# Third sweep reworked: neighbour rows scaled on the Scalar engine, pairwise sums on the Vector engine, b2 added by GpSimd, and a rescheduled finish

A Trainium2 kernel in raw Bass, reviewed for correctness before it was run.

## The reference

~~~python
import numpy as np
import jax
import jax.numpy as jnp
def _softmax(x, axis=-1):
    return jax.nn.softmax(x, axis=axis)
def _gelu(x):
    return jax.nn.gelu(x, approximate=True)
def _silu(x):
    return jax.nn.silu(x)
def _sigmoid(x):
    return jax.nn.sigmoid(x)
def _layernorm(x, axis=-1, eps=1e-05):
    m = jnp.mean(x, axis=axis, keepdims=True)
    v = jnp.var(x, axis=axis, keepdims=True)
    return (x - m) / jnp.sqrt(v + eps)
def _scatter_add(tgt, idx, src, axis=0):
    return tgt.at[idx].add(src)
def _segment_sum(src, seg, n):
    return jax.ops.segment_sum(src, seg, n)
kernel_name = 'mk_adj_preln_d2_adj_r2_510ff8'
def setup_inputs(seed: int=0):
    np.random.seed(seed)
    _w = jnp.asarray
    def _rec_inputs():
        import jax
        import jax.numpy as jnp
        _gk = jax.random.key(seed)
        x = -0.000929 + 1 * jax.random.normal(jax.random.fold_in(_gk, 1), (4096, 128), jnp.float32)
        _a = jax.random.bernoulli(jax.random.fold_in(_gk, 2), 0.00390625, (4096, 4096))
        _a = jnp.logical_or(_a, jnp.eye(4096, dtype=bool))
        _af = _a.astype(jnp.float32)
        _af = _af * jax.random.uniform(jax.random.fold_in(_gk, 3), (4096, 4096), jnp.float32, 0.05, 1)
        adj = _af
        return (x, adj)
    x, adj = _rec_inputs()
    def _L0_gnn_setup():
        import jax, jax.numpy as jnp
        import numpy as np
        N = 4096
        H = 128
        key = jax.random.key(seed)
        k_x, k_A, k_W = jax.random.split(key, 3)
        x = jax.random.normal(k_x, (N, H), dtype=jnp.float32)
        A = jax.random.uniform(k_A, (N, N), dtype=jnp.float32)
        alpha = jnp.array([0.5], dtype=jnp.float32)
        bound = 1.0 / np.sqrt(H)
        W = jax.random.uniform(k_W, (H, H), dtype=jnp.float32, minval=-bound, maxval=bound)
        b = jnp.zeros((H,), dtype=jnp.float32)
        t = jnp.zeros((1,), dtype=jnp.float32)
        return {'t': t, 'x': x, 'A': A, 'alpha': alpha, 'W': W, 'b': b}
    _L0_gnn_all = _L0_gnn_setup()
    _L0_gnn_in = {k: v for k, v in _L0_gnn_all.items() if k in ('t', 'alpha', 'W', 'b')}
    del _L0_gnn_all
    def _L1_gnn_setup():
        import jax, jax.numpy as jnp
        import numpy as np
        def _lap_mul(A, x):
            d = 1.0 / jnp.sqrt(jnp.sum(A, axis=-1))
            return d[:, None] * (A @ (d[:, None] * x))
        key = jax.random.key(seed)
        k1, k2, k3, k4, k5, k6 = jax.random.split(key, 6)
        N, D_IN, D_OUT = (2048, 128, 128)
        x = jax.random.normal(k1, (N, D_IN), dtype=jnp.float32)
        A = jax.random.uniform(k2, (N, N), dtype=jnp.float32)
        s1 = 1.0 / np.sqrt(D_IN)
        W1 = jax.random.uniform(k3, (D_IN, D_OUT), minval=-s1, maxval=s1, dtype=jnp.float32)
        b1 = jax.random.uniform(k4, (D_OUT,), minval=-s1, maxval=s1, dtype=jnp.float32)
        W2 = jax.random.uniform(k5, (D_IN, D_OUT), minval=-s1, maxval=s1, dtype=jnp.float32)
        b2 = jax.random.uniform(k6, (D_OUT,), minval=-s1, maxval=s1, dtype=jnp.float32)
        return {'x': x, 'A': A, 'W1': W1, 'b1': b1, 'W2': W2, 'b2': b2, 'sigma': 1, 'k': 4}
    _L1_gnn_all = _L1_gnn_setup()
    _L1_gnn_in = {k: v for k, v in _L1_gnn_all.items() if k in ('W1', 'b1', 'W2', 'b2')}
    del _L1_gnn_all
    return {'x': x, 'adj': adj, 'L0_gnn_t': _L0_gnn_in['t'], 'L0_gnn_alpha': _L0_gnn_in['alpha'], 'L0_gnn_W': _L0_gnn_in['W'], 'L0_gnn_b': _L0_gnn_in['b'], 'L1_gnn_W1': _L1_gnn_in['W1'], 'L1_gnn_b1': _L1_gnn_in['b1'], 'L1_gnn_W2': _L1_gnn_in['W2'], 'L1_gnn_b2': _L1_gnn_in['b2']}
def reference(x, adj, L0_gnn_t, L0_gnn_alpha, L0_gnn_W, L0_gnn_b, L1_gnn_W1, L1_gnn_b1, L1_gnn_W2, L1_gnn_b2):
    import jax
    import jax.numpy as jnp
    def _L0_gnn_ref(t, x, A, alpha, W, b):
        import jax, jax.numpy as jnp
        import numpy as np
        N = 4096
        H = 128
        a = alpha[0]
        A_prime = a * A
        diag = jnp.diagonal(A_prime) + (1.0 - a)
        A_prime = A_prime.at[jnp.arange(N), jnp.arange(N)].set(diag)
        out_degree = A_prime.sum(axis=1)
        inv_deg = jnp.where(out_degree == 0.0, 0.0, 1.0 / out_degree)
        x = inv_deg[:, None] * A_prime @ x
        x = x @ W.T + b
        return jax.nn.relu(x)
    def _L1_gnn_ref(x, A, W1, b1, W2, b2, sigma, k):
        import jax, jax.numpy as jnp
        import numpy as np
        def _lap_mul(A, x):
            d = 1.0 / jnp.sqrt(jnp.sum(A, axis=-1))
            return d[:, None] * (A @ (d[:, None] * x))
        z = _lap_mul(A, x) @ W1 + b1
        z = jax.nn.leaky_relu(z, negative_slope=0.1)
        sq = jnp.sum(z * z, axis=-1)
        d2 = sq[:, None] + sq[None, :] - 2.0 * (z @ z.T)
        d2 = jnp.maximum(d2, 0.0)
        S = jnp.sqrt(d2 + 1e-10)
        S = jnp.exp(-S / (2.0 * sigma))
        order = jnp.argsort(-S, axis=-1)
        ranks = jnp.argsort(order, axis=-1)
        S = jnp.where(ranks < k, S, 0.0)
        A2 = S + A
        out = _lap_mul(A2, x) @ W2 + b2
        return out
    h = jnp.maximum(_layernorm(x, axis=-1), 0.0)
    x = x + _L0_gnn_ref(L0_gnn_t, h, adj, L0_gnn_alpha, L0_gnn_W, L0_gnn_b)
    h = jnp.maximum(_layernorm(x, axis=-1), 0.0)
    x = x + _L1_gnn_ref(h, adj, L1_gnn_W1, L1_gnn_b1, L1_gnn_W2, L1_gnn_b2, 1, 4)
    return x
_drawn_inputs = setup_inputs
def setup_inputs(seed=0):
    import zlib
    import numpy as np
    out = dict(_drawn_inputs(seed))
    spreads = {'L0_gnn_b': (0.0, 0.1)}
    factors = {'L1_gnn_b1': 2.767}
    for name, (base, spread) in spreads.items():
        noise = np.random.default_rng([zlib.crc32(name.encode()), seed]).standard_normal(out[name].shape)
        drawn = base * np.exp(spread * noise) if base else spread * noise
        out[name] = jnp.asarray(drawn.astype(out[name].dtype))
    for name, factor in factors.items():
        out[name] = (out[name] * factor).astype(out[name].dtype)
    return out
~~~

## The kernel before

This version passed the check below.

Parts that the change does not touch are left out, as marked.

~~~python
from contextlib import ExitStack
import concourse.bass as bass
from concourse import mybir
F32 = mybir.dt.float32
F32R = mybir.dt.float32r
U32 = mybir.dt.uint32
ALU = mybir.AluOpType
ACT = mybir.ActivationFunctionType
AX = mybir.AxisListType
P = 128
CHUNK = 512
K = CHUNK // P
SLOTS = 4
NEAR = 4
TOP = 8
LN_EPS = 1e-5
SIM_EPS = 1e-10
LEAK = 0.1
DMA = 16
def graph_layers(nc, x_d, at_d, alpha_d, wt_d, b_d, w1_d, b1_d, w2_d, b2_d, ident_d, out_d, u_d):
    N, H = x_d.shape
    TILES = N // P
    CHUNKS = N // CHUNK
    GROUPS = TILES // K
    LAPS = GROUPS // SLOTS
    SWEEP = CHUNKS * GROUPS
    PAIRS = CHUNKS // 2
# ... lines 28 to 31 left out
    with ExitStack() as ctx:
        def sb(name, shape, dt=F32):
            return ctx.enter_context(nc.sbuf_tensor(name, shape, dt))
        def sem(name):
            return ctx.enter_context(nc.semaphore(name))
# ... lines 37 to 79 left out
        idx8 = sb("idx8", [P, K, TOP], U32)
        dist_in = sb("dist_in", [P, K, NEAR])
        dist = sb("dist", [P, K, NEAR])
        sim_sum = sb("sim_sum", [P, K])
        sim_deg = sb("sim_deg", [P, K])
        idx_now = sb("idx_now", [P, 2, K * NEAR], U32)
        KB = 1024
        arena = sb("arena", [P, 112 * KB // 4])
        arena_at = nc.sbuf_base - 112 * KB
        def region(name, offset, shape, dt=F32):
            return nc.alloc_sbuf_tensor_at(name, shape, dt, offset=arena_at + offset * KB)
        h_t = region("h_t", 32, [P, N])
        acc = region("acc", 48, [P, K, CHUNK])
        feat_a = region("feat_a", 64, [P, TILES, P])
        feat_b = [region(f"feat_b_{x}", o, [P, TILES, P], F32R) for x, o in (("hi", 0), ("lo", 16))]
        a_parts2 = [region(f"a2_{x}", o, [P, 2, K, CHUNK], F32R) for x, o in (("hi", 80), ("lo", 96))]
        z_hi = region("z_hi", 32, [P, N], F32R)
        z_lo = region("z_lo", 48, [P, N], F32R)
        z_norm = region("z_norm", 64, [P, N], F32R)
        rows = region("rows", 0, [P, 2, N])
        feat_c = [region(f"feat_c_{x}", o, [P, TILES, P], F32R) for x, o in (("hi", 80), ("lo", 96))]
        a_parts3 = [region(f"a3_{x}", o, [P, 2, K, CHUNK], F32R) for x, o in (("hi", 0), ("lo", 16))]
        gathered = region("gathered", 32, [P, 2, K * NEAR, P])
        y_all = region("y_all", 48, [P, N])
        near_sum = region("near_sum", 64, [P, K, P])
        x1_b2 = region("x1_b2", 66, [P, K, P])
        out_sb = region("out_sb", 68, [P, 2, K, P])
        psum = ctx.enter_context(nc.psum_tensor("psum", [P, 8, CHUNK], F32))
        BANK_W, BANK_DEG, BANK_T, BANK_Q = 2, 3, 4, 5
        BANK_PAIRS = 4
        ps_w = psum[:, BANK_W, :].rearrange("p (k f) -> p k f", k=K)
        ps_deg = psum[:, BANK_DEG, 0:K]
        ps_t = psum[:, BANK_T, :]
        ps_q = psum[:, BANK_Q, :]
        x_in = sem("x_in")
        small_in = [sem(f"small_in{i}") for i in range(8)]
        load_done = [sem(f"load_done{s}") for s in range(SLOTS)]
        pe_groups = sem("pe_groups")
# ... lines 118 to 151 left out
        pair_free = sem("pair_free")
        row_ready = sem("row_ready")
        row_free = sem("row_free")
        dist_wanted = sem("dist_wanted")
        dist_ready = sem("dist_ready")
        sim_ready = sem("sim_ready")
        deg2_wanted = sem("deg2_wanted")
        feat_ready = sem("feat_ready")
        feat_c_ready = sem("feat_c_ready")
        u_stored = sem("u_stored")
        idx_ready = sem("idx_ready")
        rows_in = [sem(f"rows_in{s}") for s in range(2)]
        near_ready = sem("near_ready")
        stored = [sem(f"stored{s}") for s in range(2)]
        def free_at_first(eng, *whats):
            for what in whats:
                eng.sem_inc(what, 1)
        EARLY = 2
        at_tiles = at_d.rearrange("c g p (k n) -> g k p c n", k=K)
        def tiles(t, c):
            return t[:, bass.ds(c * K, K)] if not isinstance(c, int) else t[:, c * K:(c + 1) * K]
        def tile_at(t, i):
            return t[:, bass.ds(i, 1)] if not isinstance(i, int) else t[:, i:i + 1]
        def cols(t, c):
            return t[:, bass.ds(c * CHUNK, CHUNK)] if not isinstance(c, int) else t[:, c * CHUNK:(c + 1) * CHUNK]
        def over_features(v):
            return v.unsqueeze(2).to_broadcast([P, K, P])
        def over_tiles(v):
            return v.unsqueeze(1).to_broadcast([P, K, P])
        def wait_apart(eng, what, value):
            eng.wait_ge(what, value)
            eng.sem_inc(unread, 1)
        def tiles_of(d, c):
            return tiles(d, c)
        def early_tile(k):
            return ring[:, SLOTS // 2 + k // 2, (k % 2) * EARLY:(k % 2 + 1) * EARLY, :]
        def arrived(eng, sweep, c, g):
            before = sweep * CHUNKS * LAPS - (EARLY * LAPS if sweep == 2 else 0)
            eng.wait_ge(load_done[g % SLOTS], (c * LAPS + (g // SLOTS + 1 + before)) * DMA)
        def split_count(sweep, c, g):
            return c * GROUPS + (g + 1 + ((sweep - 1) * SWEEP - (EARLY * GROUPS if sweep == 2 else 0)))
        block = ctx.enter_context(nc.Block())
        @block.sync
        def _(sp):
            for g in range(GROUPS):
                sp.dma_start(x_sb[:, g * K:(g + 1) * K, :], x_tiles[:, g * K:(g + 1) * K, :]).then_inc(x_in, DMA)
            def load(sweep, c, g):
                n = c * GROUPS + g + (sweep * SWEEP - (EARLY * GROUPS if sweep == 2 else 0))
# ... lines 200 to 205 left out
                sp.dma_start(ring[:, g % SLOTS].rearrange("p k n -> p (k n)"),
                             at_d[c, g]).then_inc(load_done[g % SLOTS], DMA)
            for sweep in range(2):
                for g in range(GROUPS):
                    load(sweep, 0, g)
                with sp.Fori(1, CHUNKS) as c:
                    for g in range(GROUPS):
                        load(sweep, c, g)
            def load_tiles(i, first):
                for k in range(K):
                    if not first:
                        sp.wait_ge(tile_used, i * K + k + 1 - K)
                    sp.dma_start(early_tile(k), at_tiles[i, k][:, 0:EARLY, :]).then_inc(tile_in[k], DMA)
            sp.wait_ge(dve_groups, 2 * SWEEP)
            load_tiles(0, True)
# ... lines 221 to 230 left out
        def _(pe):
            def transposes(g):
# ... lines 233 to 237 left out
                last.then_inc(ht_psum, 1)
            def stream(sweep, c, par, feat, between):
                first = isinstance(c, int) and c == 0
                for g in range(GROUPS):
# ... lines 242 to 249 left out
                    if between is not None:
                        between(g)
            def stream_parts(sweep, c, par, feat, a_parts, between):
                for g in range(GROUPS):
                    if sweep == 1 and isinstance(c, int) and c == 0:
# ... lines 255 to 269 left out
                    if between is not None:
                        between(g)
            def weights(n, rhs):
                pe.wait_ge(w_used, n + 1)
                for k in range(K):
                    last = nc.tensor.matmul(ps_w[:, k, :], prod_t[:, k * P:(k + 1) * P], rhs[:, :], start=True, stop=True)
                return last
            def finish1(c, g):
                if g == 1:
                    pe.wait_ge(y1_ready, c + 1)
                    weights(c, wt)
                    for k in range(K):
                        last = nc.tensor.matmul(ps_deg[:, k:k + 1], deg_part[:, k * P:(k + 1) * P], ones[:, 0:1], start=True, stop=True)
                    last.then_inc(w_ready, 1)
            def finish2(c, g):
                if g == 0:
                    pe.wait_ge(y_ready, c + 1)
                    weights(c + CHUNKS, w1).then_inc(w_ready, 1)
                if g == 3:
                    pe.wait_ge(z_ready, c + 1)
                    pe.wait_ge(z_done, c + 1)
                    for k in range(K):
                        last = nc.tensor.transpose(ps_t[:, k * P:(k + 1) * P], norm[:, k, :], ident[:, :])
                    last.then_inc(zt_psum, 1)
                if g == 5:
                    pe.wait_ge(zt_split, c + 1)
                    pe.wait_ge(q_done, c + 1)
                    nc.tensor.matmul(ps_q, ones[:, :], z_sq_t[:, :], start=True, stop=True).then_inc(q_psum, 1)
            def finish3(c, g):
                if g == 5:
                    pe.wait_ge(near_ready, c + 1)
                    pe.wait_ge(y3_ready, c + 1)
                    for k in range(K):
                        last = nc.tensor.transpose(ps_t[:, k * P:(k + 1) * P], near_sum[:, k, :], ident[:, :])
                    last.then_inc(near_psum, 1)
                if g == 7:
                    pe.wait_ge(y3_ready, c + 2)
                    weights(c + 2 * CHUNKS, w2).then_inc(w_ready, 1)
            free_at_first(pe, zt_psum, q_psum, near_psum)
            def run_sweep(first, stream, before, finish):
                stream(first, 0, before)
                with pe.Fori(0, (CHUNKS - first) // 2 - 1) as i:
                    for j in range(1, 3):
                        stream(i * 2 + (first + j), j % 2, lambda g, c=i * 2 + (first + j), j=j: finish(c, g))
                stream(CHUNKS - 1, 1, lambda g: finish(CHUNKS - 1, g))
            for i in range(1, 8):
                pe.wait_ge(small_in[i], DMA)
            pe.wait_ge(consts, 1)
            run_sweep(0, lambda c, par, b: stream(0, c, par, feat_a, b), None, lambda c, g: finish1(c - 1, g))
            run_sweep(0, lambda c, par, b: stream_parts(1, c, par, feat_b, a_parts2, b),
                      lambda g: finish1(CHUNKS - 1, g), lambda c, g: finish2(c - 1, g))
            for g in range(GROUPS):
                finish2(CHUNKS - 1, g)
            pe.wait_ge(z_done, CHUNKS + 1)
            pe.wait_ge(q_done, CHUNKS + 1)
            pe.wait_ge(w_used, 2 * CHUNKS + 1)
            for b in range(EARLY):
                nc.tensor.matmul(psum[:, b, :], zeros[:, 0:P], zeros[:, :], start=True, stop=False, skip_group_check=True)
            def early(i, k):
                pe.wait_ge(feat_ready, i + 1)
                pe.wait_ge(tile_in[k], (i + 1) * DMA)
                for b in range(EARLY):
                    last = nc.tensor.matmul(psum[:, b, :], feat_now[:, k, :], early_tile(k)[:, b, :],
                                            start=False, stop=False, skip_group_check=True)
                last.then_inc(tile_used, 1)
            def distances(i, lag):
                for k in range(K):
                    pe.wait_ge(z_staged, i * K + (k + 1))
                    for q in range(PAIRS):
# ... lines 339 to 341 left out
                        for m, (lhs, rhs) in enumerate(parts):
                            for b in range(2):
                                last = nc.tensor.matmul(psum[:, BANK_PAIRS + 2 * (q % 2) + b, :], lhs, cols(rhs, 2 * q + b),
                                                        start=(m == 0), stop=(m == len(parts) - 1))
                        last.then_inc(pair_ready, 1)
                    if lag:
                        early(i - 2, k)
            for i in range(2):
                distances(i, False)
            with pe.Fori(2, GROUPS) as i:
                distances(i, True)
            for i in range(GROUPS - 2, GROUPS):
                for k in range(K):
                    early(i, k)
            pe.wait_ge(pair_free, TILES * PAIRS + 2)
            pe.wait_ge(y_kept, EARLY)
            run_sweep(EARLY, lambda c, par, b: stream_parts(2, c, par, feat_c, a_parts3, b),
                      lambda g: finish3(0, g), lambda c, g: finish3(c - 2, g))
            for c in range(CHUNKS - 2, CHUNKS):
                for g in range(GROUPS):
                    finish3(c, g)
        @block.scalar
        def _(act):
            for i, (to, of) in enumerate(((alpha, alpha_d), (ident, ident_d), (wt, wt_d), (w1, w1_d), (w2, w2_d),
                                          (b_row, b_d), (b1_row, b1_d), (b2_row, b2_d))):
                act.dma_start(to[:, :], of).then_inc(small_in[i], DMA)
            free_at_first(act, h1_ready, sq_ready)
            for par in range(2):
                act.sem_inc(stored[par], DMA)
            def h_of(g):
                act.wait_ge(h_norm, g + 1)
                nc.scalar.activation(feat_a[:, g * K:(g + 1) * K, :], h1[:, g * K:(g + 1) * K, :], ACT.Relu).then_inc(h_ready, 1)
            def ht_of(g):
                act.wait_ge(ht_psum, g + 1)
                nc.scalar.activation(cols(h_t, g), psum[:, BANK_T + g % 2, :], ACT.Copy, scale=beta[:, 0:1]).then_inc(ht_ready, 1)
            for g in range(GROUPS):
                h_of(g)
# ... lines 379 to 381 left out
            def features(c):
                act.wait_ge(norm_ready, c + 1)
                nc.scalar.activation(tiles(h1, c), norm[:, :, :], ACT.Relu)
                nc.scalar.activation(tiles(d_col, c), pow_out[:, 1, :], ACT.Copy)
                act.wait_ge(feat_b_ready, c + 1)
                for k in range(K):
                    nc.scalar.activation(feat_now[:, k, :], norm[:, k, :], ACT.Relu, scale=pow_out[:, 1, k:k + 1])
                act.drain()
                nc.scalar.activation(tiles(feat_b[0], c), feat_now[:, :, :], ACT.Copy).then_inc(h1_ready, 1)
            with act.Fori(0, CHUNKS - 1) as c:
                features(c)
            def upper(sweep, c, g, a_parts):
                act.wait_ge(pe_groups, split_count(sweep, c, g) + (SWEEP - 2))
                arrived(act, sweep, c, g)
                nc.scalar.activation(a_parts[0][:, g % 2], ring[:, g % SLOTS], ACT.Copy).then_inc(hi_ready, 1)
            def finish2(c, par, g):
                if g == 1:
                    act.wait_ge(pe_groups, c * GROUPS + (SWEEP + GROUPS))
                    act.wait_ge(w_ready, c + CHUNKS)
                    nc.scalar.activation(prod_t[:, :], psum[:, par, :], ACT.Copy).then_inc(y_ready, 1)
                if g == 4:
                    act.drain()
# ... lines 404 to 408 left out
                if g == 5:
                    act.wait_ge(zt_psum, c + 2)
                    act.wait_ge(q_psum, c + 1)
                    nc.scalar.activation(cols(z_hi, c), ps_t, ACT.Copy)
                    nc.scalar.activation(z_sq_t[:, :], ps_t, ACT.Square).then_inc(zt_split, 1)
                if g == 7:
                    act.wait_ge(q_psum, c + 2)
                    nc.scalar.activation(cols(z_norm, c), ps_q, ACT.Copy, scale=-0.5).then_inc(q_split, 1)
            def chunk2(c, before, par):
                for g in range(GROUPS):
                    upper(1, c, g, a_parts2)
# ... lines 420 to 433 left out
            def similarities(i, last):
                act.wait_ge(dist_ready, i + 1)
                nc.scalar.activation(tiles(sim, i), dist[:, :, :], ACT.Exp, scale=-0.5).then_inc(sim_ready, 1)
            def rows_of(i, before):
                for k in range(K):
                    act.wait_ge(row_free, i * K + (k + 1))
                    for half_row in range(2):
                        for q in range(half_row * PAIRS // 2, (half_row + 1) * PAIRS // 2):
                            wait_apart(act, pair_ready, (i * K + k) * PAIRS + (q + 1))
                            nc.scalar.activation(rows[:, k % 2, q * 2 * CHUNK:(q + 1) * 2 * CHUNK],
                                                 psum[:, BANK_PAIRS + 2 * (q % 2):BANK_PAIRS + 2 * (q % 2) + 2, :].rearrange("p b n -> p (b n)"),
                                                 ACT.Relu, scale=-2.0, bias=tile_at(sq_col, i * K + k)).then_inc(pair_free, 1)
                        act.drain()
                        part = rows[:, k % 2, half_row * N // 2:(half_row + 1) * N // 2]
                        last = nc.scalar.activation(part, part, ACT.Copy, scale=-1.0)
                    last.then_inc(row_ready, 1)
                    if k == 1 and before:
                        similarities(i - 1, False)
            rows_of(0, False)
            with act.Fori(1, GROUPS) as i:
                rows_of(i, True)
            similarities(GROUPS - 1, True)
            def keep(c, par):
                nc.scalar.activation(cols(y_all, c), psum[:, par, :], ACT.Copy).then_inc(y_kept, 1)
            def chunk3(c, before, store, slot):
                for g in range(GROUPS):
                    upper(2, c, g, a_parts3)
                    if g == 1 and before is not None:
                        act.wait_ge(pe_groups, split_count(2, c, g) + (SWEEP - 2))
                        keep(c - 1, before)
                    if g == 3 and store is not None:
                        store_out(store, slot)
            def store_out(c, slot):
                act.wait_ge(w_used, c + (2 * CHUNKS + 2))
                act.dma_start(tiles_of(out_tiles, c), out_sb[:, slot]).then_inc(stored[slot], DMA)
            act.wait_ge(tile_used, TILES)
            act.wait_ge(row_free, TILES + 2)
            for b in range(EARLY):
                keep(b, b)
            chunk3(EARLY, None, None, None)
            chunk3(EARLY + 1, 0, 0, 0)
            with act.Fori(EARLY // 2 + 1, CHUNKS // 2) as i:
                chunk3(i * 2, 1, i * 2 - 3, 1)
                chunk3(i * 2 + 1, 0, i * 2 - 2, 0)
            act.wait_ge(pe_groups, split_count(2, CHUNKS - 1, GROUPS - 1) + SWEEP)
            keep(CHUNKS - 1, 1)
            for c in range(CHUNKS - 3, CHUNKS):
                store_out(c, c % 2)
            for slot in range(2):
                act.wait_ge(stored[slot], (CHUNKS // 2 + 1) * DMA)
        @block.vector
        def _(dve):
            free_at_first(dve, w_used, z_done, q_done, y3_ready, feat_b_ready)
            dve.wait_ge(x_in, GROUPS * DMA)
            for t in range(TILES):
                nc.vector.bn_stats(stats[:, t, :], x_sb[:, t, :])
            dve.drain()
            for t in range(TILES):
                nc.vector.bn_aggr(mean_var[:, t, :], stats[:, t, :])
            dve.drain()
            nc.vector.tensor_scalar(var_eps[:, :], mean_var[:, :, 1], LN_EPS, None, ALU.add).then_inc(var_ready, 1)
            dve.wait_ge(small_in[0], DMA)
            nc.vector.tensor_scalar(beta[:, :], alpha[:, :], -1.0, 1.0, ALU.mult, ALU.add)
            dve.wait_ge(rstd_ready, 1)
            for t in range(TILES):
                last = nc.vector.tensor_scalar(h1[:, t, :], x_sb[:, t, :], mean_var[:, t, 0:1], rstd0[:, t:t + 1],
                                               ALU.subtract, ALU.mult)
                if t % K == K - 1:
                    last.then_inc(h_norm, 1)
            def row_sums(c, g):
# ... lines 504 to 509 left out
                else:
                    nc.vector.tensor_tensor(a, a, r, ALU.add).then_inc(dve_groups, 1)
            def fold_sums():
                dve.drain()
# ... lines 514 to 516 left out
            def mix(c, par):
                dve.wait_ge(pe_groups, (c + 1) * GROUPS)
                nc.vector.scalar_tensor_tensor(out=prod_t[:, :], in0=psum[:, par, :], scalar=alpha[:, 0:1], in1=cols(h_t, c),
                                               op0=ALU.mult, op1=ALU.add).then_inc(y1_ready, 1)
            def finish1_a(c):
                dve.wait_ge(w_ready, c + 1)
                nc.vector.tensor_copy(tiles(deg, c), ps_deg)
                nc.vector.tensor_copy(pow_in[:, 1, :], ps_deg)
# ... lines 525 to 534 left out
                dve.drain()
                nc.vector.tensor_tensor(work[:, :, :], ps_w, over_features(inv_deg[:, :]), ALU.mult).then_inc(w_used, 1)
                dve.drain()
                nc.vector.tensor_tensor(work[:, :, :], work[:, :, :], over_tiles(b_row[:, :]), ALU.add)
# ... lines 539 to 548 left out
                dve.wait_ge(h1_ready, c + 1)
                nc.vector.tensor_scalar(pow_in[:, 0, :], mean_var[:, 0:K, 1], LN_EPS, None, ALU.add).then_inc(pow_wanted, 1)
            def finish1_b(c):
                dve.wait_ge(pow_ready, c + 1)
# ... lines 553 to 556 left out
            def finish1_c(c):
                dve.wait_ge(h1_ready, c + 2)
                nc.vector.tensor_tensor(tiles(feat_b[1], c), feat_now[:, :, :], tiles(feat_b[0], c).bitcast(F32),
                                        ALU.subtract).then_inc(feat_b_ready, 1)
            dve.wait_ge(small_in[5], DMA)
            def sums_of(c, before, par=None):
                if before is not None:
                    mix(before, par)
# ... lines 565 to 584 left out
            def finish2(c, g):
                if g == 2:
                    dve.drain()
                    dve.wait_ge(w_ready, c + (CHUNKS + 1))
                    for k in range(K):
                        last = nc.vector.scalar_tensor_tensor(out=work[:, k, :], in0=ps_w[:, k, :], scalar=tile_at(d_col, c * K + k),
                                                              in1=b1_row[:, :], op0=ALU.mult, op1=ALU.add)
                    last.then_inc(w_used, 1)
                    dve.drain()
                    dve.wait_ge(h1_ready, CHUNKS + 1)
                    dve.wait_ge(zt_psum, c + 1)
                    dve.wait_ge(sq_ready, c + 1)
                    nc.vector.scalar_tensor_tensor(out=norm[:, :, :], in0=work[:, :, :], scalar=LEAK, in1=work[:, :, :],
                                                   op0=ALU.mult, op1=ALU.max).then_inc(z_ready, 1)
                if g == 6:
                    dve.wait_ge(zt_split, c + 1)
                    nc.vector.tensor_tensor(cols(z_lo, c), ps_t, cols(z_hi, c).bitcast(F32), ALU.subtract).then_inc(z_done, 1)
                if g == 7:
                    dve.wait_ge(q_split, c + 1)
                    low = cols(z_norm, c)[P // 2:P]
                    nc.vector.scalar_tensor_tensor(out=low, in0=ps_q[P // 2:P], scalar=-0.5, in1=low.bitcast(F32),
                                                   op0=ALU.mult, op1=ALU.subtract).then_inc(q_done, 1)
            def chunk2(c, before):
                for g in range(GROUPS):
                    lower(1, c, g, a_parts2)
# ... lines 610 to 615 left out
                    elif g == 5:
                        finish1_c(CHUNKS - 1)
            dve.wait_ge(small_in[6], DMA)
            chunk2(0, None)
            with dve.Fori(1, CHUNKS) as c:
# ... lines 621 to 623 left out
            dve.sem_inc(row_free, 2)
            def search(i, before):
                dve.drain()
                for k in range(K):
# ... lines 628 to 630 left out
                    nc.vector.max_index(idx8[:, k, :], top8[:, k, :], rows[:, k % 2, :]).then_inc(row_free, 1)
                    if k == 2 and before:
                        degrees(i - 1)
                dve.drain()
                nc.vector.tensor_copy(tiles(near, i), idx8[:, :, 0:NEAR])
                nc.vector.tensor_scalar(dist_in[:, :, :], top8[:, :, 0:NEAR], -1.0, SIM_EPS, ALU.mult, ALU.add).then_inc(dist_wanted, 1)
            def degrees(i):
                dve.wait_ge(sim_ready, i + 1)
                nc.vector.tensor_reduce(sim_sum[:, :], tiles(sim, i), AX.X, ALU.add)
                dve.drain()
                nc.vector.tensor_tensor(sim_deg[:, :], sim_sum[:, :], tiles(deg, i), ALU.add).then_inc(deg2_wanted, 1)
            search(0, False)
            with dve.Fori(1, GROUPS) as i:
                search(i, True)
            degrees(GROUPS - 1)
            def lay_indices(c, par):
                nc.vector.tensor_copy(idx_now[:, par, :].rearrange("p (k j) -> p k j", k=K), tiles(near, c)).then_inc(idx_ready, 1)
            def near_sums(c, par, uses):
                dve.wait_ge(rows_in[par], uses * (K * NEAR * DMA))
                dve.wait_ge(near_psum, c + 1)
                for j in range(NEAR):
                    for k in range(K):
                        s = tile_at(sim, c * K + k)[:, 0, j:j + 1]
                        row = gathered[:, par, k * NEAR + j, :]
                        if j == 0:
                            last = nc.vector.tensor_scalar(near_sum[:, k, :], row, s, None, ALU.mult)
                        else:
                            last = nc.vector.scalar_tensor_tensor(out=near_sum[:, k, :], in0=row, scalar=s, in1=near_sum[:, k, :],
                                                                  op0=ALU.mult, op1=ALU.add)
                    if j < NEAR - 1:
                        dve.drain()
                last.then_inc(near_ready, 1)
            def product(c):
                dve.wait_ge(y_kept, c + 1)
                dve.wait_ge(w_ready, c + 2 * CHUNKS)
                dve.wait_ge(near_psum, c + 2)
                nc.vector.tensor_tensor(prod_t[:, :], ps_t, cols(y_all, c), ALU.add).then_inc(y3_ready, 1)
            def outputs(c, par, uses):
                dve.drain()
                nc.vector.tensor_tensor(x1_b2[:, :, :], tiles(x_sb, c), over_tiles(b2_row[:, :]), ALU.add)
                dve.drain()
                dve.wait_ge(w_ready, c + (2 * CHUNKS + 1))
                dve.wait_ge(stored[par], uses * DMA)
                for k in range(K):
                    last = nc.vector.scalar_tensor_tensor(out=out_sb[:, par, k, :], in0=ps_w[:, k, :], scalar=tile_at(d2_col, c * K + k),
                                                          in1=x1_b2[:, k, :], op0=ALU.mult, op1=ALU.add)
                last.then_inc(w_used, 1)
            def chunk3(c, par, uses, out, out_uses):
                for g in range(GROUPS):
                    lower(2, c, g, a_parts3)
                    if g == 1 and out is not None:
                        outputs(out, 1 - par, out_uses)
                    if g == 4:
                        near_sums(c - EARLY, par, uses)
                        lay_indices(c, par)
                    if g == 6:
                        product(c - EARLY)
            dve.wait_ge(small_in[7], DMA)
            dve.drain()
            for par in range(2):
                lay_indices(par, par)
            chunk3(EARLY, 0, 1, None, None)
            chunk3(EARLY + 1, 1, 1, 0, 1)
            with dve.Fori(EARLY // 2 + 1, CHUNKS // 2) as i:
                chunk3(i * 2, 0, i, i * 2 - 3, i - 1)
                chunk3(i * 2 + 1, 1, i, i * 2 - 2, i)
            outputs(CHUNKS - 3, 1, CHUNKS // 2 - 1)
            for c in range(CHUNKS - 2, CHUNKS):
                near_sums(c, c % 2, CHUNKS // 2)
                product(c)
                outputs(c, c % 2, CHUNKS // 2)
        @block.gpsimd
        def _(pool):
            nc.gpsimd.memset(neg_half[:, :], -0.5)
            nc.gpsimd.memset(half[:, :, :], 0.5)
            nc.gpsimd.memset(pick[:, :].bitcast(F32), 0.0)
            nc.gpsimd.memset(zeros[:, :], 0.0)
            pool.drain()
            nc.gpsimd.memset(pick[0:1, :].bitcast(F32), 1.0)
            pool.drain()
            nc.gpsimd.memset(pick[P // 2:P // 2 + 1, :].bitcast(F32), 1.0)
            pool.drain()
            nc.gpsimd.memset(ones[:, :], 1.0).then_inc(consts, 1)
            pool.wait_ge(var_ready, 1)
            nc.gpsimd.tensor_tensor(rstd0[:, :], var_eps[:, :], neg_half[:, :], ALU.pow).then_inc(rstd_ready, 1)
            with pool.Fori(0, CHUNKS) as c:
                pool.wait_ge(pow_wanted, c + 1)
                nc.gpsimd.tensor_tensor(pow_out[:, :, :], pow_in[:, :, :],
                                        neg_half[:, 0:2 * K].rearrange("p (a k) -> p a k", a=2), ALU.pow).then_inc(pow_ready, 1)
            def stage(i, k):
                at = (bass.ds((i * K + k) * P, P) if not isinstance(i, int) else slice((i * K + k) * P, (i * K + k + 1) * P))
                nc.gpsimd.tensor_copy(z_hi_now[:, k, :], z_hi[:, at].bitcast(F32))
                nc.gpsimd.tensor_copy(z_lo_now[:, k, :], z_lo[:, at].bitcast(F32)).then_inc(z_staged, 1)
            def roots(i):
                pool.wait_ge(dist_wanted, i + 1)
                nc.gpsimd.tensor_tensor(dist[:, :, :], dist_in[:, :, :], half[:, :, :], ALU.pow).then_inc(dist_ready, 1)
            def scaled(i, first):
                pool.wait_ge(deg2_wanted, i + 1)
                nc.gpsimd.tensor_tensor(tiles(d2_col, i), sim_deg[:, :], neg_half[:, 0:K], ALU.pow)
                pool.drain()
                if not first:
                    pool.wait_ge(tile_used, i * K)
                    pool.wait_ge(u_stored, i * DMA)
                nc.gpsimd.tensor_tensor(feat_now[:, :, :], tiles(h1, i), over_features(tiles(d2_col, i)),
                                        ALU.mult).then_inc(feat_ready, 1)
                pool.drain()
                pool.dma_start(tiles_of(u_tiles, i), feat_now[:, :, :]).then_inc(u_stored, DMA)
                nc.gpsimd.tensor_copy(tiles(feat_c[0], i), feat_now[:, :, :])
                pool.drain()
                nc.gpsimd.tensor_tensor(tiles(feat_c[1], i), feat_now[:, :, :], tiles(feat_c[0], i).bitcast(F32),
                                        ALU.subtract).then_inc(feat_c_ready, 1)
            def step(i, before):
                for k in range(K):
                    pool.wait_ge(pair_ready, (i * K + k + 1) * PAIRS)
                    stage(i + 1, k)
                if before:
                    scaled(i - 1, before == "first")
                roots(i)
            pool.wait_ge(z_done, CHUNKS + 1)
            for k in range(K):
                stage(0, k)
            step(0, None)
            step(1, "first")
            with pool.Fori(2, GROUPS - 1) as i:
                step(i, "later")
            scaled(GROUPS - 2, False)
            roots(GROUPS - 1)
            scaled(GROUPS - 1, False)
            pool.wait_ge(u_stored, GROUPS * DMA)
            with pool.Fori(0, CHUNKS // 2) as i:
                for par in range(2):
                    wait_apart(pool, idx_ready, i * 2 + (par + 1))
                    for m in range(K * NEAR):
                        nc.gpsimd.indirect_dma_start(
                            out=gathered[:, par, m, :], out_offset=None, in_=u_d,
                            in_offset=bass.IndirectOffsetOnAxis(ap=idx_now[:, par, m:m + 1], axis=0)).then_inc(rows_in[par], DMA)
def kernel(x, adj, L0_gnn_t, L0_gnn_alpha, L0_gnn_W, L0_gnn_b, L1_gnn_W1, L1_gnn_b1, L1_gnn_W2, L1_gnn_b2):
    import numpy as np
    import concourse.bacc as bacc
    from concourse.bass_utils import run_bass_kernel_spmd
    n, h = x.shape
    blocks = np.asarray(adj).T.reshape(n // CHUNK, K, P, n // CHUNK, CHUNK).transpose(3, 0, 2, 1, 4)
    arrays = {
# ... lines 774 to 779 left out
        "b1": np.ascontiguousarray(np.broadcast_to(np.asarray(L1_gnn_b1), (P, h))),
        "w2": np.ascontiguousarray(L1_gnn_W2),
        "b2": np.ascontiguousarray(np.broadcast_to(np.asarray(L1_gnn_b2), (P, h))),
        "ident": np.eye(P, dtype=np.float32),
    }
    nc = bacc.Bacc("TRN2", target_bir_lowering=False, num_devices=1)
    ins = [nc.dram_tensor(f"in_{k}", a.shape, mybir.dt.from_np(a.dtype), kind="ExternalInput").ap() for k, a in arrays.items()]
    out = nc.dram_tensor("out", (n, h), F32, kind="ExternalOutput").ap()
    scratch = nc.dram_tensor("scaled_features", (n, h), F32, kind="Internal").ap()
# ... lines 789 to 792 left out
~~~

## The change

The change takes work off the Vector engine in the last sweep. The Scalar engine multiplies the gathered neighbour rows by their similarities, four rows at a time as they arrive. The Vector engine then needs only two wide additions per chunk to form `near_sum`. GpSimd adds `b2` into `x_sb` during the distance phase, so `outputs` no longer builds `x1_b2`. The transpose, product, weight and store steps move to later groups, so that no engine waits long for another.

~~~diff
--- before.py
+++ after.py
@@ -101,9 +101,8 @@
         a_parts3 = [region(f"a3_{x}", o, [P, 2, K, CHUNK], F32R) for x, o in (("hi", 0), ("lo", 16))]
         gathered = region("gathered", 32, [P, 2, K * NEAR, P])
         y_all = region("y_all", 48, [P, N])
         near_sum = region("near_sum", 64, [P, K, P])
-        x1_b2 = region("x1_b2", 66, [P, K, P])
         out_sb = region("out_sb", 68, [P, 2, K, P])
         psum = ctx.enter_context(nc.psum_tensor("psum", [P, 8, CHUNK], F32))
         BANK_W, BANK_DEG, BANK_T, BANK_Q = 2, 3, 4, 5
         BANK_PAIRS = 4
@@ -160,14 +159,17 @@
         feat_c_ready = sem("feat_c_ready")
         u_stored = sem("u_stored")
         idx_ready = sem("idx_ready")
         rows_in = [sem(f"rows_in{s}") for s in range(2)]
+        rows_scaled = sem("rows_scaled")
         near_ready = sem("near_ready")
+        b2_added = sem("b2_added")
         stored = [sem(f"stored{s}") for s in range(2)]
         def free_at_first(eng, *whats):
             for what in whats:
                 eng.sem_inc(what, 1)
         EARLY = 2
+        NEAR_AT = 4
         at_tiles = at_d.rearrange("c g p (k n) -> g k p c n", k=K)
         def tiles(t, c):
             return t[:, bass.ds(c * K, K)] if not isinstance(c, int) else t[:, c * K:(c + 1) * K]
         def tile_at(t, i):
@@ -294,30 +296,38 @@
                 if g == 5:
                     pe.wait_ge(zt_split, c + 1)
                     pe.wait_ge(q_done, c + 1)
                     nc.tensor.matmul(ps_q, ones[:, :], z_sq_t[:, :], start=True, stop=True).then_inc(q_psum, 1)
-            def finish3(c, g):
-                if g == 5:
-                    pe.wait_ge(near_ready, c + 1)
-                    pe.wait_ge(y3_ready, c + 1)
-                    for k in range(K):
-                        last = nc.tensor.transpose(ps_t[:, k * P:(k + 1) * P], near_sum[:, k, :], ident[:, :])
-                    last.then_inc(near_psum, 1)
-                if g == 7:
-                    pe.wait_ge(y3_ready, c + 2)
-                    weights(c + 2 * CHUNKS, w2).then_inc(w_ready, 1)
+            def turn_near(c):
+                pe.wait_ge(near_ready, c + 1)
+                pe.wait_ge(y3_ready, c + 1)
+                for k in range(K):
+                    last = nc.tensor.transpose(ps_t[:, k * P:(k + 1) * P], near_sum[:, k, :], ident[:, :])
+                last.then_inc(near_psum, 1)
+            def weigh3(c):
+                pe.wait_ge(y3_ready, c + 2)
+                weights(c + 2 * CHUNKS, w2).then_inc(w_ready, 1)
+            def finish3(c, g, near_at):
+                if g == 2:
+                    weigh3(c - 3)
+                if g == near_at:
+                    turn_near(c - 2)
+            def first3(g):
+                if g == 0:
+                    turn_near(0)
+                finish3(3, g, GROUPS - 1)
             free_at_first(pe, zt_psum, q_psum, near_psum)
-            def run_sweep(first, stream, before, finish):
-                stream(first, 0, before)
-                with pe.Fori(0, (CHUNKS - first) // 2 - 1) as i:
+            def run_sweep(stream, before, finish):
+                stream(0, 0, before)
+                with pe.Fori(0, CHUNKS // 2 - 1) as i:
                     for j in range(1, 3):
-                        stream(i * 2 + (first + j), j % 2, lambda g, c=i * 2 + (first + j), j=j: finish(c, g))
+                        stream(i * 2 + j, j % 2, lambda g, c=i * 2 + j: finish(c, g))
                 stream(CHUNKS - 1, 1, lambda g: finish(CHUNKS - 1, g))
             for i in range(1, 8):
                 pe.wait_ge(small_in[i], DMA)
             pe.wait_ge(consts, 1)
-            run_sweep(0, lambda c, par, b: stream(0, c, par, feat_a, b), None, lambda c, g: finish1(c - 1, g))
-            run_sweep(0, lambda c, par, b: stream_parts(1, c, par, feat_b, a_parts2, b),
+            run_sweep(lambda c, par, b: stream(0, c, par, feat_a, b), None, lambda c, g: finish1(c - 1, g))
+            run_sweep(lambda c, par, b: stream_parts(1, c, par, feat_b, a_parts2, b),
                       lambda g: finish1(CHUNKS - 1, g), lambda c, g: finish2(c - 1, g))
             for g in range(GROUPS):
                 finish2(CHUNKS - 1, g)
             pe.wait_ge(z_done, CHUNKS + 1)
@@ -354,13 +364,17 @@
                 for k in range(K):
                     early(i, k)
             pe.wait_ge(pair_free, TILES * PAIRS + 2)
             pe.wait_ge(y_kept, EARLY)
-            run_sweep(EARLY, lambda c, par, b: stream_parts(2, c, par, feat_c, a_parts3, b),
-                      lambda g: finish3(0, g), lambda c, g: finish3(c - 2, g))
+            stream_parts(2, EARLY, 0, feat_c, a_parts3, None)
+            stream_parts(2, EARLY + 1, 1, feat_c, a_parts3, first3)
+            with pe.Fori(EARLY // 2 + 1, CHUNKS // 2) as i:
+                for par in range(2):
+                    stream_parts(2, i * 2 + par, par, feat_c, a_parts3, lambda g, c=i * 2 + par: finish3(c, g, NEAR_AT + 1))
+            weigh3(CHUNKS - 3)
             for c in range(CHUNKS - 2, CHUNKS):
-                for g in range(GROUPS):
-                    finish3(c, g)
+                turn_near(c)
+                weigh3(c)
         @block.scalar
         def _(act):
             for i, (to, of) in enumerate(((alpha, alpha_d), (ident, ident_d), (wt, wt_d), (w1, w1_d), (w2, w2_d),
                                           (b_row, b_d), (b1_row, b1_d), (b2_row, b2_d))):
@@ -454,31 +468,45 @@
                 rows_of(i, True)
             similarities(GROUPS - 1, True)
             def keep(c, par):
                 nc.scalar.activation(cols(y_all, c), psum[:, par, :], ACT.Copy).then_inc(y_kept, 1)
-            def chunk3(c, before, store, slot):
+            def store_out(c, slot):
+                act.wait_ge(w_used, c + (2 * CHUNKS + 2))
+                act.dma_start(tiles_of(out_tiles, c), out_sb[:, slot]).then_inc(stored[slot], DMA)
+            def scale_rows(c, par, uses, k):
+                wait_apart(act, rows_in[par], uses * (K * NEAR * DMA) + (k + 1) * NEAR * DMA)
+                for j in range(NEAR):
+                    row = gathered[:, par, k * NEAR + j, :]
+                    last = nc.scalar.activation(row, row, ACT.Copy, scale=tile_at(sim, c * K + k)[:, 0, j:j + 1])
+                last.then_inc(rows_scaled, 1)
+            def chunk3(c, par, uses, before, store, slot, near_at):
                 for g in range(GROUPS):
                     upper(2, c, g, a_parts3)
                     if g == 1 and before is not None:
                         act.wait_ge(pe_groups, split_count(2, c, g) + (SWEEP - 2))
                         keep(c - 1, before)
-                    if g == 3 and store is not None:
+                    for k in range(K):
+                        if g == min(near_at - 3 + k, near_at - 1):
+                            scale_rows(c - EARLY, par, uses, k)
+                    if g == GROUPS - 1 and store is not None:
                         store_out(store, slot)
-            def store_out(c, slot):
-                act.wait_ge(w_used, c + (2 * CHUNKS + 2))
-                act.dma_start(tiles_of(out_tiles, c), out_sb[:, slot]).then_inc(stored[slot], DMA)
             act.wait_ge(tile_used, TILES)
             act.wait_ge(row_free, TILES + 2)
             for b in range(EARLY):
                 keep(b, b)
-            chunk3(EARLY, None, None, None)
-            chunk3(EARLY + 1, 0, 0, 0)
+            chunk3(EARLY, 0, 0, None, None, None, GROUPS)
+            chunk3(EARLY + 1, 1, 0, 0, 0, 0, GROUPS - 2)
             with act.Fori(EARLY // 2 + 1, CHUNKS // 2) as i:
-                chunk3(i * 2, 1, i * 2 - 3, 1)
-                chunk3(i * 2 + 1, 0, i * 2 - 2, 0)
+                chunk3(i * 2, 0, i - 1, 1, i * 2 - 3, 1, NEAR_AT)
+                chunk3(i * 2 + 1, 1, i - 1, 0, i * 2 - 2, 0, NEAR_AT)
+            for k in range(K):
+                scale_rows(CHUNKS - 2, 0, CHUNKS // 2 - 1, k)
             act.wait_ge(pe_groups, split_count(2, CHUNKS - 1, GROUPS - 1) + SWEEP)
             keep(CHUNKS - 1, 1)
-            for c in range(CHUNKS - 3, CHUNKS):
+            store_out(CHUNKS - 3, 1)
+            for k in range(K):
+                scale_rows(CHUNKS - 1, 1, CHUNKS // 2 - 1, k)
+            for c in range(CHUNKS - 2, CHUNKS):
                 store_out(c, c % 2)
             for slot in range(2):
                 act.wait_ge(stored[slot], (CHUNKS // 2 + 1) * DMA)
         @block.vector
@@ -644,62 +672,55 @@
                 search(i, True)
             degrees(GROUPS - 1)
             def lay_indices(c, par):
                 nc.vector.tensor_copy(idx_now[:, par, :].rearrange("p (k j) -> p k j", k=K), tiles(near, c)).then_inc(idx_ready, 1)
-            def near_sums(c, par, uses):
-                dve.wait_ge(rows_in[par], uses * (K * NEAR * DMA))
+            def near_sums(c, par):
+                dve.wait_ge(rows_scaled, c * K + K)
                 dve.wait_ge(near_psum, c + 1)
-                for j in range(NEAR):
-                    for k in range(K):
-                        s = tile_at(sim, c * K + k)[:, 0, j:j + 1]
-                        row = gathered[:, par, k * NEAR + j, :]
-                        if j == 0:
-                            last = nc.vector.tensor_scalar(near_sum[:, k, :], row, s, None, ALU.mult)
-                        else:
-                            last = nc.vector.scalar_tensor_tensor(out=near_sum[:, k, :], in0=row, scalar=s, in1=near_sum[:, k, :],
-                                                                  op0=ALU.mult, op1=ALU.add)
-                    if j < NEAR - 1:
-                        dve.drain()
-                last.then_inc(near_ready, 1)
+                rows_at = gathered[:, par].rearrange("p (k j) f -> p k j f", k=K)
+                nc.vector.tensor_tensor(rows_at[:, :, 0:2], rows_at[:, :, 0:2], rows_at[:, :, 2:4], ALU.add)
+                dve.drain()
+                nc.vector.tensor_tensor(near_sum[:, :, :], rows_at[:, :, 0], rows_at[:, :, 1], ALU.add).then_inc(near_ready, 1)
             def product(c):
                 dve.wait_ge(y_kept, c + 1)
                 dve.wait_ge(w_ready, c + 2 * CHUNKS)
                 dve.wait_ge(near_psum, c + 2)
                 nc.vector.tensor_tensor(prod_t[:, :], ps_t, cols(y_all, c), ALU.add).then_inc(y3_ready, 1)
             def outputs(c, par, uses):
-                dve.drain()
-                nc.vector.tensor_tensor(x1_b2[:, :, :], tiles(x_sb, c), over_tiles(b2_row[:, :]), ALU.add)
-                dve.drain()
                 dve.wait_ge(w_ready, c + (2 * CHUNKS + 1))
                 dve.wait_ge(stored[par], uses * DMA)
                 for k in range(K):
                     last = nc.vector.scalar_tensor_tensor(out=out_sb[:, par, k, :], in0=ps_w[:, k, :], scalar=tile_at(d2_col, c * K + k),
-                                                          in1=x1_b2[:, k, :], op0=ALU.mult, op1=ALU.add)
+                                                          in1=tile_at(x_sb, c * K + k)[:, 0, :], op0=ALU.mult, op1=ALU.add)
                 last.then_inc(w_used, 1)
-            def chunk3(c, par, uses, out, out_uses):
+            def chunk3(c, par, out_uses, near_at):
                 for g in range(GROUPS):
                     lower(2, c, g, a_parts3)
-                    if g == 1 and out is not None:
-                        outputs(out, 1 - par, out_uses)
-                    if g == 4:
-                        near_sums(c - EARLY, par, uses)
+                    if g == 1 and out_uses is not None:
+                        product(c - 3)
+                    if g == 5 and out_uses is not None:
+                        outputs(c - 3, 1 - par, out_uses)
+                    if g == near_at:
+                        near_sums(c - EARLY, par)
+                        dve.drain()
                         lay_indices(c, par)
-                    if g == 6:
-                        product(c - EARLY)
-            dve.wait_ge(small_in[7], DMA)
+            dve.wait_ge(b2_added, GROUPS)
             dve.drain()
             for par in range(2):
                 lay_indices(par, par)
-            chunk3(EARLY, 0, 1, None, None)
-            chunk3(EARLY + 1, 1, 1, 0, 1)
+            chunk3(EARLY, 0, None, GROUPS - 1)
+            chunk3(EARLY + 1, 1, 1, GROUPS - 2)
             with dve.Fori(EARLY // 2 + 1, CHUNKS // 2) as i:
-                chunk3(i * 2, 0, i, i * 2 - 3, i - 1)
-                chunk3(i * 2 + 1, 1, i, i * 2 - 2, i)
+                chunk3(i * 2, 0, i - 1, NEAR_AT)
+                chunk3(i * 2 + 1, 1, i, NEAR_AT)
+            near_sums(CHUNKS - 2, 0)
+            product(CHUNKS - 3)
             outputs(CHUNKS - 3, 1, CHUNKS // 2 - 1)
-            for c in range(CHUNKS - 2, CHUNKS):
-                near_sums(c, c % 2, CHUNKS // 2)
-                product(c)
-                outputs(c, c % 2, CHUNKS // 2)
+            product(CHUNKS - 2)
+            outputs(CHUNKS - 2, 0, CHUNKS // 2)
+            near_sums(CHUNKS - 1, 1)
+            product(CHUNKS - 1)
+            outputs(CHUNKS - 1, 1, CHUNKS // 2)
         @block.gpsimd
         def _(pool):
             nc.gpsimd.memset(neg_half[:, :], -0.5)
             nc.gpsimd.memset(half[:, :, :], 0.5)
@@ -738,22 +759,27 @@
                 nc.gpsimd.tensor_copy(tiles(feat_c[0], i), feat_now[:, :, :])
                 pool.drain()
                 nc.gpsimd.tensor_tensor(tiles(feat_c[1], i), feat_now[:, :, :], tiles(feat_c[0], i).bitcast(F32),
                                         ALU.subtract).then_inc(feat_c_ready, 1)
+            def add_b2(i):
+                nc.gpsimd.tensor_tensor(tiles(x_sb, i), tiles(x_sb, i), over_tiles(b2_row[:, :]), ALU.add).then_inc(b2_added, 1)
             def step(i, before):
+                add_b2(i)
                 for k in range(K):
                     pool.wait_ge(pair_ready, (i * K + k + 1) * PAIRS)
                     stage(i + 1, k)
                 if before:
                     scaled(i - 1, before == "first")
                 roots(i)
+            pool.wait_ge(small_in[7], DMA)
             pool.wait_ge(z_done, CHUNKS + 1)
             for k in range(K):
                 stage(0, k)
             step(0, None)
             step(1, "first")
             with pool.Fori(2, GROUPS - 1) as i:
                 step(i, "later")
+            add_b2(GROUPS - 1)
             scaled(GROUPS - 2, False)
             roots(GROUPS - 1)
             scaled(GROUPS - 1, False)
             pool.wait_ge(u_stored, GROUPS * DMA)
~~~

## The check

The check is the build for the chip, then a run in the instruction-level simulator with its race detector on. The run must end, and the outputs must be finite and agree with the reference within bounds. The ways it can end:

A. it passes
B. a data race: two accesses to the same memory (SBUF, PSUM or DRAM) that nothing orders, a PSUM bank conflict among them
C. a semaphore race: a wait that different increments can meet, or an increment or clear that is not ordered with a wait and can change what the wait sees
D. deadlock or hang: instructions wait on each other for ever, whether the build finds the cycle, the simulator stops, or the run times out
E. NaN or inf turns up in an output or on the way
F. wrong values: finite, but they differ from the reference by more than the check allows
G. a read of memory that was never written or still holds another tile's data, or an access out of bounds
H. the build refuses the kernel: no space, an operand or instruction that the hardware rules do not allow, or a check of the builder such as low-precision accumulation
I. the chip stops the program with an error

## The review, before the run

**Partial waits on `rows_in` (least trusted).** Pool issues `K * NEAR` = 16 indirect DMAs per chunk back to back, all with `.then_inc(rows_in[par], DMA)`. Nothing waits between them. The old reader waited once, for `uses * (K * NEAR * DMA)`, which is every increment issued so far: 256, 512 and so on.

The new reader waits in four steps: `uses * (K * NEAR * DMA) + (k + 1) * NEAR * DMA`. For chunk 0 these are 64, 128, 192 and 256.
- Only 256 names a unique set of increments. While all 16 gathers are in flight, 64 can be reached by any four of them, or by engine completions spread over many.
- The code then reads and overwrites rows `k * NEAR + j` as if gathers 0 to 3 had landed.
- The Trainium skill's DMA page says that DMAs in flight on one queue are not ordered in completion. It asks for one semaphore per in-flight transfer, because a later DMA's early completions can fill an earlier one's count.
- No other DMA wait shown relies on such a prefix. `small_in` has one semaphore per load, `x_in` is awaited only at `GROUPS * DMA`, and `u_stored` has one store in flight.
- `wait_apart` only adds an increment of `unread`. It does not order the gathers.

A detector that asks which increments can meet a wait should object at `scale_rows(0, 0, 0, 0)`. One that takes the Pool queue as FIFO would accept it.

**`gathered` afterwards.** The k=3 wait is the full count. DVE waits `rows_scaled >= c * K + K`, adds in place, drains, writes `near_sum`, drains again, and only then runs `lay_indices`. So `idx_now` and the buffer are reused safely.

**`sim` read on ACT.** ACT wrote it itself, but `act.wait_ge(tile_used, TILES)` closes the chain `sim_ready` → `deg2_wanted` → `feat_ready` → `tile_used`. Safe.

**`x_sb` and b2.** Pool waits `small_in[7]` and `z_done >= 9`. DVE's last `x_sb` writes lie before drains in `finish2`. `add_b2` runs for i = 0, 1, 2..6 and 7, which is 8 increments against `b2_added >= 8`. Safe.

**`near_sum`, `ps_t`, `prod_t`.**
- `near_sums(c)` needs `near_psum >= c + 1`, so the previous transpose is done.
- `turn_near(c)` needs `y3_ready >= c + 1`, so the previous product has read bank 4.
- `product(c)` needs `w_ready >= c + 16`, so the previous weights have read `prod_t`.

**`ps_w` and `out_sb`.** `w_used` stands at 17 when the sweep begins. `weigh3(c)` needs c+17, `outputs(c)` raises it to c+18, and `store_out(c)` needs c+18. `stored[0]` is awaited at 16, 32, 48 and 64 for chunks 0, 2, 4 and 6; `stored[1]` likewise for the odd chunks. Both finish at 80.

**PSUM banks 0 and 1.** Parities are unchanged for c = 2..7. `keep(c-1)` stays at g=1 with wait 8c+112, which equals the PE count after chunk c-1. The last wait is 176 = 128 + 48.

**Deadlock.**
- `near_sums(0)` at (2,7) feeds `turn_near(0)` at (3,0), `product(0)` at (3,1), `weigh3(0)` at (3,2), `outputs(0)` at (3,5) and the store at (3,7).
- Chunks 4 to 7 run product at 1, weights at 2, sums at 4, transpose and outputs at 5, store at 7.
- In the tail, ACT scales chunk 6, keeps 7, stores 5, then scales 7. DVE reaches `outputs(5)` without needing chunk 7's scaled rows, so no cycle forms.
- `idx_ready` gets 8 increments for 8 waits.

**Shapes and numerics.** `rows_at[:, :, 0:2]` is [P, 4, 2, 128], three free dimensions, in-place on an identical address. `ACT.Copy` with a [P, 1] scale is already used with `beta`. Summation order changes only rounding. Dropping `x1_b2` leaves no visible user.

Chances: A 25%, B 11%, C 57%, D 2%, E 0.5%, F 2%, G 0.5%, H 1.5%, I 0.5%.

Forecast: C.

## The result

The version failed with a semaphore race.

~~~text
SemaphoreRace: Activation (I-3106) waits for semaphore $162 rows_in0 >= 64, which can be met by Pool (I-5006) (incremented it to 16), Pool (I-5009) (incremented it to 32), Pool (I-5012) (incremented it to 48), Pool (I-5015) (incremented it to 64) and also by Pool (I-5042) (incremented it to 208), Pool (I-5045) (incremented it to 224), Pool (I-5048) (incremented it to 240), Pool (I-5051) (incremented it to 256): on hardware the wait may pass after either.
~~~

## The repair

A later version passed the same check. Against the failing version:

~~~diff
--- before.py
+++ after.py
@@ -153,19 +153,19 @@
         row_free = sem("row_free")
         dist_wanted = sem("dist_wanted")
         dist_ready = sem("dist_ready")
         sim_ready = sem("sim_ready")
         deg2_wanted = sem("deg2_wanted")
         feat_ready = sem("feat_ready")
         feat_c_ready = sem("feat_c_ready")
         u_stored = sem("u_stored")
         idx_ready = sem("idx_ready")
-        rows_in = [sem(f"rows_in{s}") for s in range(2)]
+        rows_in = [[sem(f"rows_in{s}_{k}") for k in range(K)] for s in range(2)]
         rows_scaled = sem("rows_scaled")
         near_ready = sem("near_ready")
         b2_added = sem("b2_added")
         stored = [sem(f"stored{s}") for s in range(2)]
         def free_at_first(eng, *whats):
             for what in whats:
                 eng.sem_inc(what, 1)
         EARLY = 2
         NEAR_AT = 4
@@ -467,19 +467,19 @@
             with act.Fori(1, GROUPS) as i:
                 rows_of(i, True)
             similarities(GROUPS - 1, True)
             def keep(c, par):
                 nc.scalar.activation(cols(y_all, c), psum[:, par, :], ACT.Copy).then_inc(y_kept, 1)
             def store_out(c, slot):
                 act.wait_ge(w_used, c + (2 * CHUNKS + 2))
                 act.dma_start(tiles_of(out_tiles, c), out_sb[:, slot]).then_inc(stored[slot], DMA)
             def scale_rows(c, par, uses, k):
-                wait_apart(act, rows_in[par], uses * (K * NEAR * DMA) + (k + 1) * NEAR * DMA)
+                wait_apart(act, rows_in[par][k], uses * (NEAR * DMA) + NEAR * DMA)
                 for j in range(NEAR):
                     row = gathered[:, par, k * NEAR + j, :]
                     last = nc.scalar.activation(row, row, ACT.Copy, scale=tile_at(sim, c * K + k)[:, 0, j:j + 1])
                 last.then_inc(rows_scaled, 1)
             def chunk3(c, par, uses, before, store, slot, near_at):
                 for g in range(GROUPS):
                     upper(2, c, g, a_parts3)
                     if g == 1 and before is not None:
                         act.wait_ge(pe_groups, split_count(2, c, g) + (SWEEP - 2))
@@ -783,19 +783,19 @@
             roots(GROUPS - 1)
             scaled(GROUPS - 1, False)
             pool.wait_ge(u_stored, GROUPS * DMA)
             with pool.Fori(0, CHUNKS // 2) as i:
                 for par in range(2):
                     wait_apart(pool, idx_ready, i * 2 + (par + 1))
                     for m in range(K * NEAR):
                         nc.gpsimd.indirect_dma_start(
                             out=gathered[:, par, m, :], out_offset=None, in_=u_d,
-                            in_offset=bass.IndirectOffsetOnAxis(ap=idx_now[:, par, m:m + 1], axis=0)).then_inc(rows_in[par], DMA)
+                            in_offset=bass.IndirectOffsetOnAxis(ap=idx_now[:, par, m:m + 1], axis=0)).then_inc(rows_in[par][m // NEAR], DMA)
 def kernel(x, adj, L0_gnn_t, L0_gnn_alpha, L0_gnn_W, L0_gnn_b, L1_gnn_W1, L1_gnn_b1, L1_gnn_W2, L1_gnn_b2):
     import numpy as np
     import concourse.bacc as bacc
     from concourse.bass_utils import run_bass_kernel_spmd
     n, h = x.shape
     blocks = np.asarray(adj).T.reshape(n // CHUNK, K, P, n // CHUNK, CHUNK).transpose(3, 0, 2, 1, 4)
     arrays = {
         "x": np.ascontiguousarray(x),
         "at": np.ascontiguousarray(blocks).reshape(n // CHUNK, n // CHUNK, P, K * CHUNK),
~~~

## Why

**The fault.** Three of the four waits on one semaphore try to name part of a burst of DMAs that can all be in flight together. Pool issues the gathers of a chunk in `for m in range(K * NEAR):`, 16 of them. Each ends in `.then_inc(rows_in[par], DMA)`, and nothing waits between one gather and the next.

The new reader on the Scalar engine is `wait_apart(act, rows_in[par], uses * (K * NEAR * DMA) + (k + 1) * NEAR * DMA)`. With `uses` = 0 the thresholds are 64, 128, 192 and 256 for k = 0 to 3. The code behind the k=0 wait needs gathers m = 0 to 3. A count of 64 says only that four gathers' worth of increments arrived, and does not say which gathers made them.

**The message, counted out.** `rows_in0 >= 64` arises only for `par` = 0, `uses` = 0, k = 0. That is `scale_rows(0, 0, 0, 0)`, called from `chunk3(EARLY, 0, 0, None, None, None, GROUPS)`.

The increments to 16, 32, 48 and 64 are I-5006, I-5009, I-5012 and I-5015, three numbers apart. They are m = 0 to 3, the intended set. I-5042, at 36 above I-5006, is m = 12, and it raises the count to 13 × 16 = 208. I-5051 is m = 15, at 256. So the tool names the four gathers of k = 3 as another set that can meet the same wait. In that order the Scalar engine would scale rows 0 to 3 before they had landed.

The earlier version waited once, for `uses * (K * NEAR * DMA)` with `uses` from 1. That threshold equals every increment issued up to then, so only one set of gathers could meet it. It passed.

**The repair.** Three lines work together.
- `rows_in = [[sem(f"rows_in{s}_{k}") for k in range(K)] for s in range(2)]` makes one semaphore per buffer half and per k.
- `.then_inc(rows_in[par][m // NEAR], DMA)` sends the four gathers of a given k to their own semaphore.
- `uses * (NEAR * DMA) + NEAR * DMA` waits for 64, 128, 192 and 256 over the four uses.

Each threshold is now the full count of that semaphore up to that chunk.

The next chunk of the same `par` cannot add to it early. Pool waits for `idx_ready`, which `lay_indices` raises for that next chunk only after the current chunk's `near_sums`. `near_sums` waits for `rows_scaled` at `c * K + K`, which the Scalar engine reaches only after all four waits of the chunk. So at most four gathers are in flight per semaphore.

This cures the fault rather than silencing the check, because a satisfied wait now implies that precisely the rows about to be read have landed. The early start after four rows is kept.

**What has nothing to do with it.** The repair leaves alone `add_b2` and `b2_added`, the removal of `x1_b2`, `turn_near`, `weigh3`, `first3`, the two wide additions in `near_sums`, and the moved groups. The repaired version passed with all of them. `wait_apart` stands in both versions, so it was neither the cause of this fault nor a protection against it.

**Not settled.** The message shown names only the wait for 64. The waits for 128 and 192, and the partial waits of later chunks, have the same form, but no run shows them reported separately. Whether the failing version would have given wrong values is not shown either.

## On a chip

Possibly, as wrong values: the Trainium skill's DMA page says that the engines of one transfer finish independently, and reports stale data on trn2 when two DMAs in flight shared one semaphore. Here a row scaled too early would hold old bytes, and the late gather would then overwrite it with unscaled data. This rests on that page and on the code; no run on a chip is shown.

## The review in hindsight

The review was right and placed the fault at the reported wait. The deciding step was to write the thresholds as numbers, 64, 128, 192 and 256, set them against 16 gathers with no wait between them, and conclude that "Only 256 names a unique set of increments." It named `scale_rows(0, 0, 0, 0)`, which the message's `rows_in0 >= 64` confirms. It also noted that the old reader waited for the full count, which explains why the earlier version passed.

The 25% left for a pass fits the remark that a detector which "takes the Pool queue as FIFO would accept it". The result answers that: the tool let gathers m = 12 to 15, issued last on the same queue, meet a wait meant for m = 0 to 3.

Its other counts (`stored`, `w_used`, `b2_added`, `idx_ready`, the finish order) agree with the repaired version, which keeps those lines and passed.

## What to carry to other kernels

When a change splits one wait on a batch of DMAs into several earlier waits, check whether each threshold equals the sum of all increments that can have been issued on that semaphore by that point. A partial count does not name the first DMAs issued, even when all come from one queue. Give each group that is waited for separately its own semaphore, and check that the group's next use cannot start before the current wait has passed and the data it guards has been read.
